# A change to a kernel

A Trainium2 kernel in raw Bass. Each change is traced through the code before it is run; then its result is given, and at the end why.

## The inputs

From the reference program:

~~~python
kernel_name = 'mk_macaron_d1_jaxref_r8_30e8dd'
_drawn_inputs = setup_inputs
def setup_inputs(seed: int=0):
    np.random.seed(seed)
    _w = jnp.asarray
    def _L0_attn_setup():
        import jax, jax.numpy as jnp
        import numpy as np
        B, T, D = (4, 256, 128)
        NUM_HEADS, HEAD_DIM = (16, 64)
        ROPE_THETA = 10000.0
        def precompute_freqs_cis(dim, max_seq_len, theta=10000.0):
            inv_freq = 1.0 / theta ** (jnp.arange(0, dim, 2, dtype=jnp.float32) / dim)
            freqs = jnp.outer(jnp.arange(max_seq_len, dtype=jnp.float32), inv_freq)
            return (jnp.cos(freqs), jnp.sin(freqs))
        def apply_rotary_emb(x, cos, sin):
            c = cos[None, None, :, :]
            s = sin[None, None, :, :]
            x1, x2 = jnp.split(x.astype(jnp.float32), 2, axis=-1)
            return jnp.concatenate([x1 * c - x2 * s, x1 * s + x2 * c], axis=-1).astype(x.dtype)
        key = jax.random.key(seed)
        ks = jax.random.split(key, 5)
        scale = 1.0 / np.sqrt(D)
        return {'x': jax.random.normal(ks[0], (B, T, D), dtype=jnp.float32), 'wq': jax.random.normal(ks[1], (NUM_HEADS * HEAD_DIM, D), dtype=jnp.float32) * scale, 'wk': jax.random.normal(ks[2], (NUM_HEADS * HEAD_DIM, D), dtype=jnp.float32) * scale, 'wv': jax.random.normal(ks[3], (NUM_HEADS * HEAD_DIM, D), dtype=jnp.float32) * scale, 'wo': jax.random.normal(ks[4], (D, NUM_HEADS * HEAD_DIM), dtype=jnp.float32) * scale}
    _L0_attn_in = _L0_attn_setup()
    def _L0_ffn_setup():
        import jax, jax.numpy as jnp
        import numpy as np
        DIM = 128
        HIDDEN = 384
        SCALE = 1.0 / 127.0
        def _dequant(w_int, dtype):
            return w_int.astype(dtype) * jnp.asarray(SCALE, dtype)
        key = jax.random.key(seed)
        k_x, k_g, k_u, k_d = jax.random.split(key, 4)
        x = jax.random.normal(k_x, (4, 256, DIM), dtype=jnp.float32)
        w_gate = jax.random.randint(k_g, (HIDDEN, DIM), -127, 128, dtype=jnp.int32)
        w_up = jax.random.randint(k_u, (HIDDEN, DIM), -127, 128, dtype=jnp.int32)
        w_down = jax.random.randint(k_d, (DIM, HIDDEN), -127, 128, dtype=jnp.int32)
        return {'x': x, 'w_gate': w_gate, 'w_up': w_up, 'w_down': w_down}
    _L0_ffn_in = _L0_ffn_setup()
    _d = {'L0_attn_x': _L0_attn_in['x'], 'L0_attn_wq': _L0_attn_in['wq'], 'L0_attn_wk': _L0_attn_in['wk'], 'L0_attn_wv': _L0_attn_in['wv'], 'L0_attn_wo': _L0_attn_in['wo'], 'L0_ffn_w_gate': _L0_ffn_in['w_gate'], 'L0_ffn_w_up': _L0_ffn_in['w_up'], 'L0_ffn_w_down': _L0_ffn_in['w_down']}
    _x0 = _d['L0_attn_x']
    _d['L0_attn_x'] = jax.random.normal(jax.random.fold_in(jax.random.key(seed), 1), (4, 1024, 128), dtype=_x0.dtype)
    del _x0
    return _d
def setup_inputs(seed=0):
    import zlib
    import numpy as np
    out = dict(_drawn_inputs(seed))
    spreads = {}
    factors = {'L0_attn_wq': 8.0, 'L0_attn_wk': 8.0, 'L0_attn_wv': 8.0, 'L0_attn_wo': 8.0}
    for name, (base, spread) in spreads.items():
        noise = np.random.default_rng([zlib.crc32(name.encode()), seed]).standard_normal(out[name].shape)
        drawn = base * np.exp(spread * noise) if base else spread * noise
        out[name] = jnp.asarray(drawn.astype(out[name].dtype))
    for name, factor in factors.items():
        out[name] = (out[name] * factor).astype(out[name].dtype)
    return out
~~~

## The kernel

This version passes the check below. Parts that the changes do not touch are left out, as marked.

~~~python
import concourse.bass as bass
from concourse import mybir
from collections import namedtuple
from contextlib import ExitStack
F32 = mybir.dt.float32
F32R = mybir.dt.float32r
BF16 = mybir.dt.bfloat16
INT32 = mybir.dt.int32
ACT = mybir.ActivationFunctionType
ALU = mybir.AluOpType
AX = mybir.AxisListType
BATCH, SEQ, DIM = 4, 1024, 128
HEADS, HEAD_DIM, HIDDEN = 16, 64, 384
# ... lines 14 to 18 left out
P = 128
CHUNK = 512
N_CHUNKS = TOKENS // CHUNK
FF_TILES = HIDDEN // P
PAIRS = HEADS // 2
ALL_PAIRS = BATCH * PAIRS
BLOCKS = SEQ // P
HALF = HEAD_DIM // 2
# ... lines 27 to 29 left out
def some(count):
    return not isinstance(count, int) or count > 0
def settle(engine):
    engine.nop(nofuse=True)
# ... lines 34 to 38 left out
def macaron_half(nc, tag, x, x_arrived, x_rest_arrived, weights, mean_of, eps_col, mem_a, mem_b, banks, xn_out,
                 x_out, stored, ahead):
    (gate_high, gate_low), (up_high, up_low), w_down = weights
    with ExitStack() as ctx:
        def sem(name):
            return ctx.enter_context(nc.semaphore(f"{tag}_{name}"))
        def sb(name, shape, dt=F32):
            return ctx.enter_context(nc.sbuf_tensor(f"{tag}_{name}", shape, dt))
# ... lines 47 to 56 left out
        high_done, low_done = sem("high_done"), sem("low_done")
# ... lines 58 to 70 left out
        def cols(c):
# ... lines 72 to 80 left out
        with nc.Block() as block:
# ... lines 82 to 295 left out
            def _(sp):
                def body(i):
                    for u in range(2):
                        c = 2 * i + u
                        if norm_b:
                            sp.wait_ge(xn_b_low_done, c + 1)
                            sp.dma_start(xn_out[:, :, cols(c)], xn_b_parts[u][:].bitcast(F32)).then_inc(stored[u], 16)
                        else:
                            sp.wait_ge(x_done, c + 1)
                            sp.dma_start(x_out[:, cols(c)], x[:, cols(c)]).then_inc(stored[u], 16)
                if norm_b:
                    for n in range(PAIRS // 2):
                        sp.wait_ge(w_low_done, n + 1)
                        for pair in (2 * n, 2 * n + 1):
                            sp.dma_start(ahead.w_out[pair], w_parts[:, pair, :, :].bitcast(F32)).then_inc(w_stored, 16)
                body(0)
                if norm_b:
                    sp.wait_ge(w_stored, 16 * PAIRS)
                    for u in range(2):
                        sp.wait_ge(stored[u], 16)
                    sp.dma_start(ahead.w_qk[:].bitcast(F32), ahead.w_out[0][:, :, 0:256]).then_inc(ahead.qk_loaded, 16)
                    sp.dma_start(ahead.w_v[:].bitcast(F32), ahead.w_out[0][:, :, 256:512]).then_inc(ahead.v_loaded, 16)
                    sp.dma_start(ahead.xn_cur[:].bitcast(F32), xn_out[:, :, 0:SEQ]).then_inc(ahead.xn_loaded, 16)
# ... lines 319 to 323 left out
def attention(nc, x, xn_dram, xn_stored, wo_pairs, ahead_of, cos, sin, tables_arrived, constants,
              probs_mem, v_stage, banks):
    ones64, tri_mask, ident, ident16, mask16 = constants
# ... lines 327 to 329 left out
    with ctx:
        def sb(name, shape, dt=F32):
            return ctx.enter_context(nc.sbuf_tensor(name, shape, dt))
# ... lines 333 to 354 stand in the diff
        probs = probs_mem[:].rearrange("p (s h c) -> p s h c", s=4, h=2)
# ... lines 356 to 388 stand in the diff
        def proj_unit(p2, u, n):
            return 12 * p2 + 8 * u + n + 1
        def v_unit(quad, n):
            return 12 * quad + 4 + n + 1
        def sums_through(p, s):
# ... lines 394 to 409 stand in the diff
                        pe.wait_ge(xn_loaded, 16 * (p2 + 1))
                freed = proj_unit(p2, u, 0 if ahead else n) - 1
                if some(freed):
                    pe.wait_ge(proj_free, freed)
                out = (ahead_banks[n] if ahead else proj_bank)[:]
                w, xs = slice(t * P, (t + 1) * P), slice(c * CHUNK, (c + 1) * CHUNK)
                nc.tensor.matmul(out, w_qk[:, 0, w], xn_cur[:, 0, xs], start=True, stop=False)
                nc.tensor.matmul(out, w_qk[:, 0, w], xn_cur[:, 1, xs], start=False, stop=False)
                nc.tensor.matmul(out, w_qk[:, 1, w], xn_cur[:, 0, xs], start=False, stop=True).then_inc(proj_full, 1)
# ... lines 419 to 445 stand in the diff
                if some(2 * NS * p + 2 * s + h - 1):
                    pe.wait_ge(probs_done, 2 * NS * p + 2 * s + h - 1)
                nc.tensor.matmul(scores[h][:, x0:], k_hh[u][h][:, j * P:(j + 1) * P], q_hl[u][h][:, q], start=True, stop=False)
                if s in DIAG:
                    nc.tensor.matmul(scores[h][:, x0:x0 + P], ident16[:], mask16[:], start=False, stop=False)
                nc.tensor.matmul(scores[h][:, x0:], k_l1[u][h][:, j * P:(j + 1) * P], q_hm[u][h][:, q], start=False,
                                 stop=True).then_inc(scores_full, 1)
            def times_v(p, u, s):
                c, j = STEPS[s]
                x0 = first_col(s)
                if j == 0:
                    if some(2 * (p - 1) + c + 1):
                        pe.wait_ge(head_done, 2 * (p - 1) + c + 1)
                pe.wait_ge(probs_done, 2 * NS * p + 2 * s + 2)
                for h in range(2):
                    last = nc.tensor.matmul(out_bank[c][HEAD_DIM * h:HEAD_DIM * (h + 1), x0:],
                                            v_cur[:, u, j, HEAD_DIM * h:HEAD_DIM * (h + 1)], probs[:, s % SLOTS, h, x0:],
                                            start=(j == 0), stop=(s == LAST[c]))
                last.then_inc(out_step, 1)
            def sum_probs(p, c):
                pe.wait_ge(sum_step, sums_through(p, LAST[c]))
# ... lines 467 to 473 stand in the diff
                if c == 0:
                    pe.wait_ge(wo_loaded[u], 16 * (i + 1))
                pe.wait_ge(head_done, 2 * p + c + 1)
                pe.wait_ge(norm_free, 4 * p + 2 * c + 1)
                nc.tensor.matmul(norm_bank[:], wo_cur[:, u, :], head_out[:, c, :], start=True, stop=True).then_inc(norm_full, 1)
            def pair(i, u, first, last):
                p = 2 * i + u
                has_prev, has_next, has_next2 = not (first and u == 0), not (last and u == 1), not last
                for s in range(NS):
# ... lines 483 to 494 stand in the diff
                        times_v(p - 1, 1 - u, s - LAG + NS)
                    if s == 2 and has_prev:
                        sum_probs(p - 1, 1)
# ... lines 498 to 525 stand in the diff
                for u in range(2):
                    pair(i, u, False, False)
# ... lines 528 to 531 left out
            sum_probs(ALL_PAIRS - 1, 1)
# ... lines 533 to 557 stand in the diff
                    if some(copied0):
                        act.wait_ge(v_copied[0], copied0)
                    if some(copied1):
                        act.wait_ge(v_copied[1], copied1)
                nc.scalar.activation(v_stage[:, 2 * n:2 * n + 2, :], proj_bank[:].rearrange("p (b d) -> p b d", b=2),
                                     ACT.Copy).then_inc(proj_free, 1)
# ... lines 564 to 573 left out
            def invert(p, c):
                act.wait_ge(norm_full, 4 * p + 2 * c + 1)
                if some(2 * p + c):
                    act.wait_ge(inv_done, 2 * p + c)
                nc.scalar.activation(ln_sum[:], norm_bank[:], ACT.Ln).then_inc(norm_free, 1)
                act.wait_ge(norm_free, 4 * p + 2 * c + 1)
                if some(2 * (p - 1) + c + 1):
                    act.wait_ge(head_done, 2 * (p - 1) + c + 1)
                nc.scalar.activation(inv_sum[:, c, :], ln_sum[:], ACT.Exp, scale=-1.0).then_inc(inv_done, 1)
            def pair(i, u, first, last):
                p = 2 * i + u
                has_prev, has_next2 = not (first and u == 0), not last
# ... lines 586 to 610 stand in the diff
                for u in range(2):
# ... lines 612 to 614 left out
            invert(ALL_PAIRS - 1, 1)
# ... lines 616 to 662 stand in the diff
                dve.wait_ge(out_step, NS * p + LAST[c] + 1)
                if some(4 * (p - 1) + 2 * c + 2):
                    dve.wait_ge(norm_full, 4 * (p - 1) + 2 * c + 2)
                nc.vector.tensor_tensor(head_out[:, c, :], out_bank[c][:], inv_sum[:, c, :], ALU.mult).then_inc(head_done, 1)
            def add_to_x(p, batch, c):
                dve.wait_ge(norm_full, 4 * p + 2 * c + 2)
                cols = bass.ds(batch * SEQ + c * CHUNK, CHUNK)
                nc.vector.tensor_tensor(x[:, cols], norm_bank[:], x[:, cols], ALU.add).then_inc(norm_free, 1)
            def pair(i, u, first, last):
# ... lines 672 to 709 stand in the diff
                for u in range(2):
# ... lines 711 to 713 left out
            normalise(ALL_PAIRS - 1, 1)
# ... lines 715 to 726 stand in the diff
                if (c, j) == (1, 0):
                    return
                pool.wait_ge(probs_done, 2 * NS * p + 2 * s + 2)
                if j == 0 or (c, j) == (1, 1):
                    if some(4 * (p - 1) + 2 * c + 1):
# ... lines 732 to 734 left out
                if (c, j) == (0, 0):
# ... lines 736 to 742 stand in the diff
                        last = nc.gpsimd.tensor_tensor(acc[:, x0:], probs[:, (s - 1) % SLOTS, h, x0:], new, ALU.add)
                    else:
                        last = nc.gpsimd.tensor_tensor(acc[:, x0:], acc[:, x0:], new, ALU.add)
                last.then_inc(sum_step, 1)
# ... lines 747 to 762 stand in the diff
                for u in range(2):
# ... lines 764 to 767 left out
        def _(sp):
            def load_qk(w_index):
                sp.dma_start(w_qk[:].bitcast(F32), w_split[w_index][:, :, 0:256]).then_inc(qk_loaded, 16)
            def load_v_and_xn(w_index, batch):
                sp.dma_start(w_v[:].bitcast(F32), w_split[w_index][:, :, 256:512]).then_inc(v_loaded, 16)
# ... lines 773 to 805 stand in the diff
                    load_wo(1 - u, (2 * i + u + 1) % PAIRS)
# ... lines 807 to 826 stand in the diff
                for u in range(2):
# ... lines 828 to 832 left out
def macaron(nc, x_t, w_gate_t, w_up_t, w_down_t, w_qkv, wo_pairs, cos_d, sin_d, y_t):
    xn_dram = nc.dram_tensor("xn_scratch", [P, 2, TOKENS], F32, kind="Internal").ap()
    w_split = nc.dram_tensor("w_scratch", [PAIRS, P, 2, 512], F32, kind="Internal").ap()
    ctx = ExitStack()
    with ctx:
        def sb(name, shape, dt=F32):
            return ctx.enter_context(nc.sbuf_tensor(name, shape, dt))
# ... lines 840 to 842 left out
        cos, sin = sb("cos", [P, SEQ]), sb("sin", [P, SEQ])
        split_weights = [[sb(f"w_{n}_{part}", [P, HIDDEN], F32R) for part in ("high", "low")] for n in ("gate", "up")]
        w_down = sb("w_down", [P, FF_TILES, DIM])
        mean_of, eps_col = sb("mean_of", [P, P]), sb("eps_col", [P, 1])
        ones64, tri_mask, ident = sb("ones64", [P, HEAD_DIM]), sb("tri_mask", [P, CHUNK]), sb("ident", [P, P])
# ... lines 848 to 852 left out
        def sem(name):
            return ctx.enter_context(nc.semaphore(name))
        x_arrived, x_rest_arrived, tables_arrived = sem("x_arrived"), sem("x_rest_arrived"), sem("tables_arrived")
        w_arrived, qk_loaded, v_loaded, xn_loaded = (sem(n) for n in ("w_arrived", "qk_loaded", "v_loaded", "xn_loaded"))
        first_half = ctx.enter_context(ExitStack())
        w_plain = first_half.enter_context(nc.sbuf_tensor("w_plain", [P, PAIRS, 512], F32))
        ahead = Ahead(w_plain, w_arrived, w_split, w_qk, w_v, xn_cur, qk_loaded, v_loaded, xn_loaded)
        xn_stored, x_stored = ([sem(f"{n}_stored{u}") for u in range(2)] for n in ("xn", "x"))
        with ExitStack() as setup:
# ... lines 862 to 864 left out
            constants = setup.enter_context(nc.semaphore("constants"))
            dequantised, high_done, low_done = (setup.enter_context(nc.semaphore(n)) for n in (
                "dequantised", "w_high_done", "w_low_done"))
            with nc.Block() as block:
# ... lines 869 to 881 left out
                def _(dve):
# ... lines 883 to 889 left out
                    for n in range(2):
# ... lines 891 to 893 left out
                        high, low = split_weights[n]
                        nc.vector.tensor_copy(high[:], w_float[n][:]).then_inc(high_done, 1)
                        dve.wait_ge(high_done, n + 1)
                        nc.vector.tensor_tensor(low[:], w_float[n][:], high[:].bitcast(F32), ALU.subtract).then_inc(low_done, 1)
                    dve.wait_ge(arrived[2], 16)
                    nc.vector.tensor_scalar(w_down[:].rearrange("p k d -> p (k d)"), w_int[2][:], DEQUANT, None,
                                            ALU.mult).then_inc(dequantised, 1)
# ... lines 901 to 921 left out
        attention(nc, x, xn_dram, xn_stored, wo_pairs, ahead, cos, sin, tables_arrived,
                  (ones64, tri_mask, ident, ident16, mask16), shared_a, v_stage, banks)
        macaron_half(nc, "second", x, None, None, weights, mean_of, eps_col, mem_a, mem_b, banks, None, y_t,
                     x_stored, None)
def kernel(L0_attn_x, L0_attn_wq, L0_attn_wk, L0_attn_wv, L0_attn_wo, L0_ffn_w_gate, L0_ffn_w_up, L0_ffn_w_down):
    import numpy as np
    import concourse.bacc as bacc
# ... lines 929 to 935 stand in the diff
    angles = np.outer(inv_freq, np.arange(SEQ, dtype=np.float32)).astype(np.float32)
    c, s = np.cos(angles).astype(np.float32), np.sin(angles).astype(np.float32)
    arrays = {
        "x_t": np.ascontiguousarray(np.asarray(L0_attn_x).reshape(TOKENS, DIM).T),
# ... lines 940 to 951 stand in the diff
    r = run_bass_kernel_spmd(nc, [arrays], core_ids=[0])
    return np.asarray(r.results[0]["y_t"]).T.reshape(BATCH, SEQ, DIM)
~~~

## The check

Each version is built for the chip and then run in the instruction-level simulator with its race detector on. The run must end, and the outputs must be finite and agree with the reference within bounds. A version can fail by a data race, a semaphore race, a deadlock, NaN or inf, wrong values, a read of memory that it has not written, or a refusal by the build. The simulator fills memory that was never written with NaN and refuses most reads of bytes that still belong to an earlier tile.

## Change 1, to the kernel above

~~~diff
--- before.py
+++ after.py
@@ -333,22 +333,19 @@
         def sem(name):
             return ctx.enter_context(nc.semaphore(name))
         wo_cur = sb("wo_cur", [P, 2, DIM])
-        high = [[sb(f"high_{t}{u}", [P, SEQ], F32R) for t in "qk"] for u in range(2)]
-        low = [[sb(f"low_{t}{u}", [P, SEQ], F32R) for t in "qk"] for u in range(2)]
+        parts = [sb(f"parts{u}", [P, 2, 2, SEQ], F32R) for u in range(2)]
         k_hh = [[sb(f"k_hh{u}{h}", [P, SEQ], F32R) for h in range(2)] for u in range(2)]
         q_hl = [[sb(f"q_hl{u}{h}", [P, SEQ], F32R) for h in range(2)] for u in range(2)]
         k_l1 = [[sb(f"k_l1{u}{h}", [HEAD_DIM + 1, SEQ], F32R) for h in range(2)] for u in range(2)]
         q_hm = [[sb(f"q_hm{u}{h}", [HEAD_DIM + 1, SEQ], F32R) for h in range(2)] for u in range(2)]
         v_cur = sb("v_cur", [P, 2, BLOCKS, P])
-        swapped = sb("swapped", [P, CHUNK])
-        t_cos = sb("t_cos", [P, CHUNK])
-        t_sin = sb("t_sin", [P, CHUNK])
-        rotated = sb("rotated", [P, CHUNK])
+        terms = sb("terms", [P, 4, CHUNK])
+        rotated = sb("rotated", [P, 2, CHUNK])
         max_scratch = sb("max_scratch", [P, CHUNK])
-        max_left = sb("max_left", [P, 2 * BLOCKS])
-        max_all = sb("max_all", [P, 2 * BLOCKS])
-        neg_max_rows = sb("neg_max_rows", [2 * BLOCKS, P], F32R)
-        psum_p = [[sb(f"psum_p{c}{h}", [P, CHUNK]) for h in range(2)] for c in range(2)]
+        max_left = sb("max_left", [P, BLOCKS])
+        max_all = [sb(f"max_all{c}", [P, P]) for c in range(2)]
+        neg_max_rows = [sb(f"neg_max_rows{c}", [BLOCKS, P], F32R) for c in range(2)]
+        psum_p = sb("psum_p", [P, 2, 2, CHUNK])
         ln_sum = sb("ln_sum", [P, CHUNK])
         inv_sum = sb("inv_sum", [P, 2, CHUNK])
         head_out = sb("head_out", [P, 2, CHUNK])
@@ -356,33 +353,38 @@
         scores, out_bank = banks[0:2], banks[2:4]
         max_bank, proj_bank, norm_bank = banks[4:6], banks[6], banks[7]
         ahead_banks = banks[0:4]
-        swapped_of, rotated_of = (swapped, inv_sum[:, 0, :]), (rotated, inv_sum[:, 1, :])
-        t_cos_of, t_sin_of = (t_cos, head_out[:, 0, :]), (t_sin, head_out[:, 1, :])
-        ones_done = sem("ones_done")
+        terms_of = (terms[:], psum_p[:].rearrange("p c h n -> p (c h) n"))
+        rotated_of = (rotated[:], head_out[:])
+        ones_done, zeros_done = sem("ones_done"), sem("zeros_done")
         wo_loaded = [sem(f"wo_loaded{u}") for u in range(2)]
-        filled = [sem(f"filled{u}") for u in range(2)]
+        filled_qk = [[sem(f"filled_qk{u}{c}") for c in range(2)] for u in range(2)]
+        filled_low = [sem(f"filled_low{u}") for u in range(2)]
+        max_sent = [[sem(f"max_sent{u}{c}") for c in range(2)] for u in range(2)]
         v_copied = [sem(f"v_copied{u}") for u in range(2)]
         proj_full, proj_free = sem("proj_full"), sem("proj_free")
-        swap_done, rope_done, add_done = sem("swap_done"), sem("rope_done"), sem("add_done")
-        high_done, split_done = sem("high_done"), sem("split_done")
+        add_done, high_done, split_done = sem("add_done"), sem("high_done"), sem("split_done")
         max_full, max_free = sem("max_full"), sem("max_free")
         max_ready = sem("max_ready")
         scores_full, probs_done = sem("scores_full"), sem("probs_done")
         out_step, sum_step = sem("out_step"), sem("sum_step")
         norm_full, norm_free = sem("norm_full"), sem("norm_free")
-        ln_sum_done, inv_done, head_done = sem("ln_sum_done"), sem("inv_done"), sem("head_done")
+        inv_done, head_done = sem("inv_done"), sem("head_done")
         STEPS = [(0, j) for j in (0, 1, 3, 2)] + [(1, j) for j in (0, 1, 7, 2, 6, 3, 5, 4)]
         LAST = [3, 11]
         NS = len(STEPS)
         DIAG = [s for s, (c, j) in enumerate(STEPS) if j >= 4 * c]
         SUMS = [s for s, (c, j) in enumerate(STEPS) if (c, j) != (1, 0)]
-        MAX_TILES = [(h, i, c) for h in range(2) for i in range(BLOCKS) for c in range(i // 4 + 1)]
-        NT = len(MAX_TILES) + 1
-        TILES_OF_STEP = [2, 4, 2, 4, 2, 4, 2, 4, 0, 0, 0, 0]
-        FIRST_TILE = [sum(TILES_OF_STEP[:s]) for s in range(len(STEPS))]
         LAG = 2
         SLOTS = 4
-        N_FILL = 16 * 14
+        MAX_UNITS = ([(0, h, i, 0) for h in range(2) for i in range(4)] + [(0, None, None, None)] +
+                     [(1, h, i, k) for h in range(2) for i in range(4, 8) for k in range(2)] + [(1, None, None, None)])
+        NT = len(MAX_UNITS)
+        ROWS_UNIT = [8, NT - 1]
+        MAX_AHEAD = {4: (0, 1), 5: (2, 3), 6: (5, 6), 7: (8, 9), 8: (11, 12), 9: (15, 16), 10: (18, 19), 11: (22, 23)}
+        MAX_BEHIND = {5: (4,), 6: (7,), 7: (10,), 8: (13, 14), 9: (17,), 10: (20, 21), 11: (24,)}
+        N_QK, N_LOW, N_SENT = 16 * 8, 16 * 4, 16 * 2
+        PROJ_AT = {0: 0, 1: 1, 2: 2, 3: 3}
+        V_AT = {(0, 5): 0, (0, 7): 1, (0, 9): 2, (0, 11): 3}
         def first_col(s):
             c, j = STEPS[s]
             return max(0, P * (j - 4 * c))
@@ -394,16 +396,11 @@
             return len(SUMS) * p + len([t for t in SUMS if t <= s])
         def sums_before(p, s, back):
             return sums_through(p, s - back) if s >= back else sums_through(p - 1, s - back + NS)
-        PROJ_AT = {1: 0, 3: 1, 5: 2, 7: 3}
-        ROPE_AT = {s + 1: n for s, n in PROJ_AT.items()}
-        HIGH_AT = {s + 2: n for s, n in PROJ_AT.items()}
-        SPLIT_AT = {s + 3: n for s, n in PROJ_AT.items()}
-        V_AT = {(0, 9): 0, (0, 10): 1, (0, 11): 2, (1, 0): 3}
         block = ctx.enter_context(nc.Block())
         @block.tensor
         def _(pe):
             def project(p2, u, n, ahead=False):
-                t, c = divmod(n, 2)
+                c, t = divmod(n, 2)
                 if n == 0:
                     pe.wait_ge(qk_loaded, 16 * (2 * p2 + u + 1))
                     if u == 0:
@@ -419,27 +416,29 @@
             def project_v(quad, n):
                 if n == 0:
                     pe.wait_ge(v_loaded, 16 * (quad + 1))
-                if some(v_unit(quad, n) - 1):
-                    pe.wait_ge(proj_free, v_unit(quad, n) - 1)
+                pe.wait_ge(proj_free, v_unit(quad, n) - 1)
                 for b in range(2):
                     out, keys = proj_bank[:, 256 * b:256 * (b + 1)], slice((2 * n + b) * P, (2 * n + b + 1) * P)
                     nc.tensor.matmul(out, xn_cur[:, 0, keys], w_v[:, 0, :], start=True, stop=False)
                     nc.tensor.matmul(out, xn_cur[:, 0, keys], w_v[:, 1, :], start=False, stop=False)
                     last = nc.tensor.matmul(out, xn_cur[:, 1, keys], w_v[:, 0, :], start=False, stop=True)
                 last.then_inc(proj_full, 1)
-            def max_tile(p, u, k):
-                h, i, c = MAX_TILES[k]
-                w = CHUNK if c < i // 4 else P * (i % 4 + 1)
-                if some(NT * p + k - 1 + (k == 0)):
-                    pe.wait_ge(max_free, NT * p + k - 1 + (k == 0))
-                rows = slice(HEAD_DIM * h, HEAD_DIM * (h + 1))
-                nc.tensor.matmul(max_bank[k % 2][:, 0:w], high[u][0][rows, i * P:(i + 1) * P],
-                                 high[u][1][rows, c * CHUNK:c * CHUNK + w], start=True, stop=True).then_inc(max_full, 1)
-            def max_to_rows(p):
-                pe.wait_ge(max_ready, p + 1)
-                pe.wait_ge(max_free, NT * p + NT - 2)
-                nc.tensor.matmul(max_bank[0][0:2 * BLOCKS, 0:P], max_all[:], ident[:], start=True, stop=True).then_inc(max_full, 1)
-            def score(p, u, s, h):
+            def max_unit(p, i, u, k):
+                c, h, q, keys = MAX_UNITS[k]
+                if k in (0, ROWS_UNIT[0] + 1):
+                    pe.wait_ge(filled_qk[u][c], N_QK * (i + 1))
+                if k in ROWS_UNIT:
+                    pe.wait_ge(max_free, NT * p + k)
+                    if c == 1:
+                        pe.wait_ge(max_ready, p + 1)
+                    nc.tensor.transpose(max_bank[k % 2][:, 0:P], max_all[c][:], ident[:]).then_inc(max_full, 1)
+                else:
+                    if some(NT * p + k - 1):
+                        pe.wait_ge(max_free, NT * p + k - 1)
+                    w = CHUNK if keys < c else P * (q % 4 + 1)
+                    nc.tensor.matmul(max_bank[k % 2][:, 0:w], q_hl[u][h][:, q * P:(q + 1) * P],
+                                     k_hh[u][h][:, keys * CHUNK:keys * CHUNK + w], start=True, stop=True).then_inc(max_full, 1)
+            def score(p, i, u, s, h):
                 c, j = STEPS[s]
                 x0 = first_col(s)
                 q = slice(c * CHUNK + x0, (c + 1) * CHUNK)
@@ -467,7 +466,7 @@
                 if some(4 * p + 2 * c):
                     pe.wait_ge(norm_free, 4 * p + 2 * c)
                 for h in range(2):
-                    last = nc.tensor.matmul(norm_bank[HEAD_DIM * h:HEAD_DIM * (h + 1), :], ones64[:], psum_p[c][h][:],
+                    last = nc.tensor.matmul(norm_bank[HEAD_DIM * h:HEAD_DIM * (h + 1), :], ones64[:], psum_p[:, c, h, :],
                                             start=True, stop=True)
                 last.then_inc(norm_full, 1)
             def project_out(p, i, u, c):
@@ -483,12 +482,24 @@
                     if s == 0:
                         if first:
                             pe.wait_ge(ones_done, 4)
-                        pe.wait_ge(filled[u], N_FILL * (i + 1))
+                        pe.wait_ge(filled_low[u], N_LOW * (i + 1))
                         pe.wait_ge(v_copied[u], 16 * (i + 1))
-                    if s == 0 and has_next:
-                        pe.wait_ge(split_done, 4 * (p + 2))
+                        pe.wait_ge(max_sent[u][0], N_SENT * (i + 1))
+                    if s == 4:
+                        pe.wait_ge(max_sent[u][1], N_SENT * (i + 1))
                     for h in range(2):
-                        score(p, u, s, h)
+                        score(p, i, u, s, h)
+                    if s == 1 and has_prev:
+                        max_unit(p, i, u, ROWS_UNIT[1])
+                    if s in PROJ_AT and has_next2:
+                        project(i + 1, u, PROJ_AT[s])
+                    if has_next:
+                        for k in MAX_AHEAD.get(s, ()):
+                            max_unit(p + 1, i + u, 1 - u, k)
+                    if s == 4 and has_prev:
+                        project_out(p - 1, i - 1 + u, 1 - u, 1)
+                    if s == 8:
+                        project_out(p, i, u, 0)
                     if s >= LAG:
                         times_v(p, u, s - LAG)
                     elif has_prev:
@@ -498,28 +509,19 @@
                     if s == 6:
                         sum_probs(p, 0)
                     if has_next:
-                        for k in range(TILES_OF_STEP[s]):
-                            max_tile(p + 1, 1 - u, FIRST_TILE[s] + k)
-                    if s in PROJ_AT and has_next2:
-                        project(i + 1, u, PROJ_AT[s])
-                    if s == 4 and has_prev:
-                        project_out(p - 1, i - 1 + u, 1 - u, 1)
-                    if s == 8:
-                        project_out(p, i, u, 0)
+                        for k in MAX_BEHIND.get(s, ()):
+                            max_unit(p + 1, i + u, 1 - u, k)
                     if (u, s) in V_AT and has_next2:
                         project_v(i + 1, V_AT[u, s])
-                    if s == 8 and has_next:
-                        max_to_rows(p + 1)
             for n in range(4):
                 project(0, 0, n, ahead=True)
-            pe.wait_ge(split_done, 4)
-            for k in range(NT - 1):
-                max_tile(0, 0, k)
-                if k % 3 == 1 and k < 12:
-                    project_v(0, k // 3)
-                elif k % 3 == 1:
-                    project(0, 1, k // 3 - 4, ahead=True)
-            max_to_rows(0)
+            for n in range(4):
+                project_v(0, n)
+            for n in range(4):
+                project(0, 1, n, ahead=True)
+            pe.wait_ge(zeros_done, 2)
+            for k in range(NT):
+                max_unit(0, 0, 0, k)
             for u in range(2):
                 pair(0, u, True, False)
             with pe.Fori(1, ALL_PAIRS // 2 - 1) as i:
@@ -533,25 +535,18 @@
             project_out(ALL_PAIRS - 1, ALL_PAIRS // 2 - 1, 1, 1)
         @block.scalar
         def _(act):
-            def swap(p2, u, n, ahead=False):
-                act.wait_ge(proj_full, proj_unit(p2, u, n))
-                used = 4 * (2 * p2 + u) + n - ahead
-                if some(used):
-                    act.wait_ge(rope_done, used)
-                bank = ahead_banks[n] if ahead else proj_bank
-                for g in range(4):
-                    src = slice(HALF * (g ^ 1), HALF * (g ^ 1) + HALF)
-                    last = nc.scalar.activation(swapped_of[ahead and n % 2][HALF * g:HALF * (g + 1), :], bank[src, :], ACT.Copy)
-                last.then_inc(swap_done, 1)
-            def round_high(p2, u, n, ahead=False):
-                t, c = divmod(n, 2)
-                m = 4 * (2 * p2 + u) + n
-                if n == 0:
-                    if some(N_FILL * p2):
-                        act.wait_ge(filled[u], N_FILL * p2)
-                act.wait_ge(add_done, m + 1)
-                nc.scalar.activation(high[u][t][:, c * CHUNK:(c + 1) * CHUNK], rotated_of[ahead and n % 2][:],
-                                     ACT.Copy).then_inc(high_done, 1)
+            def round_high(p2, u, c, ahead=False):
+                m = 4 * (2 * p2 + u) + 2 * c
+                b = ahead and c
+                if c == 0:
+                    if some(N_QK * p2):
+                        act.wait_ge(filled_qk[u][0], N_QK * p2)
+                        act.wait_ge(filled_qk[u][1], N_QK * p2)
+                        act.wait_ge(filled_low[u], N_LOW * p2)
+                for t in range(2):
+                    act.wait_ge(add_done, m + t + 1)
+                    nc.scalar.activation(parts[u][:, 0, t, c * CHUNK:(c + 1) * CHUNK], rotated_of[b][:, t, :],
+                                         ACT.Copy).then_inc(high_done, 1)
             def keep_v(quad, n, copied0, copied1):
                 act.wait_ge(proj_full, v_unit(quad, n))
                 if n == 0:
@@ -586,25 +581,22 @@
                 for s in range(NS):
                     for h in range(2):
                         exponentials(p, s, h)
-                    if s in HIGH_AT and has_next2:
-                        round_high(i + 1, u, HIGH_AT[s])
-                    if s in PROJ_AT and has_next2:
-                        swap(i + 1, u, PROJ_AT[s])
+                    if s == 3 and has_next2:
+                        round_high(i + 1, u, 0)
+                    if s == 5 and has_next2:
+                        round_high(i + 1, u, 1)
                     if s == 2 and has_prev:
                         invert(p - 1, 1)
                     if s == 6:
                         invert(p, 0)
                     if (u, s) in V_AT and has_next2:
                         keep_v(i + 1, V_AT[u, s], 16 * (i + 1), 16 * (i + 1))
-            for u in range(2):
-                for n in range(5):
-                    if n < 4:
-                        swap(0, u, n, ahead=True)
-                    if n > 0:
-                        round_high(0, u, n - 1, ahead=True)
-                if u == 0:
-                    for n in range(4):
-                        keep_v(0, n, 0, 0)
+            for c in range(2):
+                round_high(0, 0, c, ahead=True)
+            for n in range(4):
+                keep_v(0, n, 0, 0)
+            for c in range(2):
+                round_high(0, 1, c, ahead=True)
             for u in range(2):
                 pair(0, u, True, False)
             with act.Fori(1, ALL_PAIRS // 2 - 1) as i:
@@ -616,47 +608,49 @@
         @block.vector
         def _(dve):
             def rope(p2, u, n, ahead=False):
-                c, b = n % 2, ahead and n % 2
+                c, t = divmod(n, 2)
                 m = 4 * (2 * p2 + u) + n
-                dve.wait_ge(swap_done, m + 1)
-                if some(m - ahead):
-                    dve.wait_ge(add_done, m - ahead)
+                b = ahead and c
+                cols = slice(c * CHUNK, (c + 1) * CHUNK)
+                dve.wait_ge(proj_full, proj_unit(p2, u, n))
+                used = m - t - (2 if ahead else 0)
+                if some(used):
+                    dve.wait_ge(add_done, used)
                 bank = ahead_banks[n] if ahead else proj_bank
-                nc.vector.tensor_tensor(t_cos_of[b][:], bank[:], cos[:, c * CHUNK:(c + 1) * CHUNK], ALU.mult).then_inc(proj_free, 1)
-                nc.vector.tensor_tensor(t_sin_of[b][:], swapped_of[b][:], sin[:, c * CHUNK:(c + 1) * CHUNK],
-                                        ALU.mult).then_inc(rope_done, 1)
-            def split(p2, u, n, ahead=False):
-                t, c = divmod(n, 2)
-                m = 4 * (2 * p2 + u) + n
+                by_cos, by_sin = (0, 2) if t == 0 else (3, 1)
+                nc.vector.tensor_tensor(terms_of[b][:, by_cos, :], bank[:], cos[:, cols], ALU.mult)
+                nc.vector.tensor_tensor(terms_of[b][:, by_sin, :], bank[:], sin[:, cols], ALU.mult).then_inc(proj_free, 1)
+            def split(p2, u, c, ahead=False):
+                m = 4 * (2 * p2 + u) + 2 * c
                 cols = slice(c * CHUNK, (c + 1) * CHUNK)
-                rotated = rotated_of[ahead and n % 2]
-                dve.wait_ge(high_done, m + 1)
-                nc.vector.tensor_tensor(low[u][t][:, cols], rotated[:], high[u][t][:, cols].bitcast(F32),
-                                        ALU.subtract).then_inc(split_done, 1)
+                for t in range(2):
+                    dve.wait_ge(high_done, m + t + 1)
+                    nc.vector.tensor_tensor(parts[u][:, 1, t, cols], rotated_of[ahead and c][:, t, :],
+                                            parts[u][:, 0, t, cols].bitcast(F32), ALU.subtract).then_inc(split_done, 1)
             def max_of(p, k):
-                h, i, c = MAX_TILES[k]
+                c, h, q, keys = MAX_UNITS[k]
                 dve.wait_ge(max_full, NT * p + k + 1)
-                col = slice(BLOCKS * h + i, BLOCKS * h + i + 1)
-                if c < i // 4:
+                col = slice(4 * h + q % 4, 4 * h + q % 4 + 1)
+                if keys < c:
                     nc.vector.reduce_max(max_left[:, col], max_bank[k % 2][:], AX.X).then_inc(max_free, 1)
                 else:
-                    w = P * (i % 4 + 1)
-                    if k:
+                    w = P * (q % 4 + 1)
+                    if some(NT * p + k):
                         dve.wait_ge(max_free, NT * p + k)
                     settle(dve)
                     nc.vector.tensor_tensor_reduce(out=max_scratch[:, 0:w], in0=max_bank[k % 2][:, 0:w],
                                                    in1=tri_mask[:, CHUNK - w:], scale=1.0, scalar=-3e38, op0=ALU.add,
-                                                   op1=ALU.max, accum_out=max_all[:, col]).then_inc(max_free, 1)
+                                                   op1=ALU.max, accum_out=max_all[c][:, col]).then_inc(max_free, 1)
             def join_max(p):
                 dve.wait_ge(max_free, NT * p + NT - 1)
-                both = max_all[:].rearrange("p (h i) -> p h i", h=2)[:, :, 4:]
-                left = max_left[:].rearrange("p (h i) -> p h i", h=2)[:, :, 4:]
-                nc.vector.tensor_tensor(both, both, left, ALU.max).then_inc(max_ready, 1)
-            def negate_rows(p, i, u):
-                dve.wait_ge(max_full, NT * p + NT)
-                if some(N_FILL * (i + u)):
-                    dve.wait_ge(filled[1 - u], N_FILL * (i + u))
-                nc.vector.tensor_scalar(neg_max_rows[:], max_bank[0][0:2 * BLOCKS, 0:P], -1.0, None,
+                nc.vector.tensor_tensor(max_all[1][:, 0:BLOCKS], max_all[1][:, 0:BLOCKS], max_left[:],
+                                        ALU.max).then_inc(max_ready, 1)
+            def negate_rows(p, i, u, c):
+                k = ROWS_UNIT[c]
+                dve.wait_ge(max_full, NT * p + k + 1)
+                if some(N_SENT * (i - 1 + u)):
+                    dve.wait_ge(max_sent[1 - u][c], N_SENT * (i + u))
+                nc.vector.tensor_scalar(neg_max_rows[c][:], max_bank[k % 2][0:BLOCKS, 0:P], -1.0, None,
                                         ALU.mult).then_inc(max_free, 1)
             def normalise(p, c):
                 dve.wait_ge(inv_done, 2 * p + c + 1)
@@ -672,38 +666,51 @@
                 p = 2 * i + u
                 has_prev, has_next, has_next2 = not (first and u == 0), not (last and u == 1), not last
                 for s in range(NS):
+                    if s == 1 and has_prev:
+                        join_max(p)
+                        negate_rows(p, i, u, 1)
+                    if s in PROJ_AT and has_next2:
+                        rope(i + 1, u, PROJ_AT[s])
                     if has_next:
-                        for k in range(TILES_OF_STEP[s]):
-                            max_of(p + 1, FIRST_TILE[s] + k)
-                    if s == 8 and has_next:
-                        join_max(p + 1)
-                    if s == 9 and has_next:
-                        negate_rows(p + 1, i + u, 1 - u)
+                        for k in MAX_AHEAD.get(s, ()):
+                            if k == ROWS_UNIT[0]:
+                                negate_rows(p + 1, i + u, 1 - u, 0)
+                            else:
+                                max_of(p + 1, k)
                     if s == 3 and has_prev:
                         normalise(p - 1, 1)
+                    if s == 3 and has_next2:
+                        split(i + 1, u, 0)
+                    if s == 5 and has_prev:
+                        add_to_x(p - 1, (2 * i + u - 1) // PAIRS, 1)
+                    if s == 5 and has_next2:
+                        split(i + 1, u, 1)
                     if s == 7:
                         normalise(p, 0)
-                    if s in SPLIT_AT and has_next2:
-                        split(i + 1, u, SPLIT_AT[s])
-                    if s in ROPE_AT and has_next2:
-                        rope(i + 1, u, ROPE_AT[s])
-                    if s == 5 and has_prev:
-                        add_to_x(p - 1, (2 * i + u - 1) // PAIRS, 1)
                     if s == 9:
                         add_to_x(p, i // (PAIRS // 2), 0)
+                    if has_next:
+                        for k in MAX_BEHIND.get(s, ()):
+                            max_of(p + 1, k)
             def rotate_ahead(u):
-                rope(0, u, 0, ahead=True)
-                for n in range(1, 4):
+                for n in range(4):
                     rope(0, u, n, ahead=True)
-                    split(0, u, n - 1, ahead=True)
-                split(0, u, 3, ahead=True)
+                    if n == 2:
+                        split(0, u, 0, ahead=True)
+                split(0, u, 1, ahead=True)
+            for c in range(2):
+                nc.vector.memset(max_all[c][:], 0.0).then_inc(zeros_done, 1)
             dve.wait_ge(tables_arrived, 32)
             rotate_ahead(0)
-            for k in range(NT - 1):
-                max_of(0, k)
-            join_max(0)
-            negate_rows(0, 0, 0)
             rotate_ahead(1)
+            dve.wait_ge(zeros_done, 2)
+            for k in range(NT):
+                if k == ROWS_UNIT[1]:
+                    join_max(0)
+                if k in ROWS_UNIT:
+                    negate_rows(0, 0, 0, MAX_UNITS[k][0])
+                else:
+                    max_of(0, k)
             for u in range(2):
                 pair(0, u, True, False)
             with dve.Fori(1, ALL_PAIRS // 2 - 1) as i:
@@ -715,12 +722,16 @@
             add_to_x(ALL_PAIRS - 1, BATCH - 1, 1)
         @block.gpsimd
         def _(pool):
-            def add_terms(p2, u, n, ahead=False):
-                m, b = 4 * (2 * p2 + u) + n, ahead and n % 2
-                pool.wait_ge(rope_done, m + 1)
-                if some(m - ahead):
-                    pool.wait_ge(split_done, m - ahead)
-                nc.gpsimd.tensor_tensor(rotated_of[b][:], t_cos_of[b][:], t_sin_of[b][:], ALU.add).then_inc(add_done, 1)
+            def add_terms(p2, u, c, ahead=False):
+                m, b = 4 * (2 * p2 + u) + 2 * c, ahead and c
+                for t in range(2):
+                    pool.wait_ge(proj_free, proj_unit(p2, u, 2 * c + 1))
+                    used = m + t - (2 if ahead else 0)
+                    if some(used):
+                        pool.wait_ge(split_done, used)
+                    settle(pool)
+                    nc.gpsimd.tensor_tensor(rotated_of[b][:, t, :], terms_of[b][:, 2 * t, :], terms_of[b][:, 2 * t + 1, :],
+                                            ALU.subtract if t == 0 else ALU.add).then_inc(add_done, 1)
             def add_probs(p, s):
                 c, j = STEPS[s]
                 x0 = first_col(s)
@@ -736,7 +747,7 @@
                     settle(pool)
                 for h in range(2):
                     new = probs[:, s % SLOTS, h, x0:]
-                    acc = psum_p[c][h]
+                    acc = psum_p[:, c, h, :]
                     if (c, j) == (0, 0):
                         last = nc.gpsimd.tensor_copy(acc[:, 0:P], new[:, 0:P])
                     elif j == 1:
@@ -747,16 +758,18 @@
             def pair(i, u, last):
                 p = 2 * i + u
                 for s in range(NS):
-                    if s in ROPE_AT and not last:
-                        add_terms(i + 1, u, ROPE_AT[s])
+                    if s == 2 and not last:
+                        add_terms(i + 1, u, 0)
+                    if s == 4 and not last:
+                        add_terms(i + 1, u, 1)
                     add_probs(p, s)
             for u in range(2):
                 for h in range(2):
                     nc.gpsimd.memset(k_l1[u][h][HEAD_DIM:HEAD_DIM + 1, :].bitcast(F32), 1.0).then_inc(ones_done, 1)
             pool.wait_ge(ones_done, 4)
             for u in range(2):
-                for n in range(4):
-                    add_terms(0, u, n, ahead=True)
+                for c in range(2):
+                    add_terms(0, u, c, ahead=True)
             for u in range(2):
                 pair(0, u, False)
             with pool.Fori(1, ALL_PAIRS // 2 - 1) as i:
@@ -773,33 +786,48 @@
                 sp.dma_start(xn_cur[:].bitcast(F32), xn_dram[:, :, bass.ds(batch * SEQ, SEQ)]).then_inc(xn_loaded, 16)
             def load_wo(u, w_index):
                 sp.dma_start(wo_cur[:, u, :], wo_pairs[w_index]).then_inc(wo_loaded[u], 16)
-            def fill(p, u):
-                (qh, kh), (ql, kl) = high[u], low[u]
+            def rows_of(u, head, part, cols):
+                rows = slice(HALF * head, HALF * (head + 1))
+                return parts[u][rows, part, :, cols].bitcast(F32)
+            def fill_qk(u, c):
+                cols = slice(c * CHUNK, (c + 1) * CHUNK)
+                for h in range(2):
+                    for part in range(2):
+                        to = slice(HEAD_DIM * part, HEAD_DIM * (part + 1))
+                        sp.dma_start(q_hl[u][h][to, cols].bitcast(F32), rows_of(u, h, part, cols)).then_inc(filled_qk[u][c], 16)
+                        sp.dma_start(k_hh[u][h][to, cols].bitcast(F32), rows_of(u, 2 + h, 0, cols)).then_inc(filled_qk[u][c], 16)
+            def fill_low(u):
+                cols = slice(0, SEQ)
+                for h in range(2):
+                    sp.dma_start(k_l1[u][h][0:HEAD_DIM, :].bitcast(F32), rows_of(u, 2 + h, 1, cols)).then_inc(filled_low[u], 16)
+                    sp.dma_start(q_hm[u][h][0:HEAD_DIM, :].bitcast(F32), rows_of(u, h, 0, cols)).then_inc(filled_low[u], 16)
+            def may_fill(p):
                 sp.wait_ge(split_done, 4 * p + 4)
                 settle(sp)
                 if some(2 * NS * (p - 1)):
                     sp.wait_ge(scores_full, 2 * NS * (p - 1))
-                for h in range(2):
-                    rows = slice(HEAD_DIM * h, HEAD_DIM * (h + 1))
-                    for dst, src in ((k_hh[u][h][0:HEAD_DIM, :], kh), (k_hh[u][h][HEAD_DIM:P, :], kh),
-                                     (q_hl[u][h][0:HEAD_DIM, :], qh), (q_hl[u][h][HEAD_DIM:P, :], ql),
-                                     (k_l1[u][h][0:HEAD_DIM, :], kl), (q_hm[u][h][0:HEAD_DIM, :], qh)):
-                        sp.dma_start(dst.bitcast(F32), src[rows, :].bitcast(F32)).then_inc(filled[u], 16)
             def copy_v(p, quad, u):
                 sp.wait_ge(proj_free, v_unit(quad, 3))
                 settle(sp)
                 if some(NS * (p - 1)):
                     sp.wait_ge(out_step, NS * (p - 1))
                 sp.dma_start(v_cur[:, u, :, :], v_stage[:, :, u * P:(u + 1) * P]).then_inc(v_copied[u], 16)
-            def send_max(p, u):
-                sp.wait_ge(max_free, NT * (p + 1))
+            def send_max(p, u, c):
+                sp.wait_ge(max_free, NT * p + ROWS_UNIT[c] + 1)
                 for h in range(2):
-                    sp.dma_start(q_hm[u][h][HEAD_DIM:HEAD_DIM + 1, :].bitcast(F32),
-                                 neg_max_rows[BLOCKS * h:BLOCKS * (h + 1), :].bitcast(F32)).then_inc(filled[u], 16)
+                    sp.dma_start(q_hm[u][h][HEAD_DIM:HEAD_DIM + 1, c * CHUNK:(c + 1) * CHUNK].bitcast(F32),
+                                 neg_max_rows[c][4 * h:4 * (h + 1), :].bitcast(F32)).then_inc(max_sent[u][c], 16)
             def pair(i, u, first, last):
                 p = 2 * i + u
-                if not (last and u == 1):
-                    fill(p + 1, 1 - u)
+                has_next = not (last and u == 1)
+                if has_next:
+                    may_fill(p + 1)
+                    fill_qk(1 - u, 0)
+                if not (first and u == 0):
+                    send_max(p, u, 1)
+                if has_next:
+                    fill_qk(1 - u, 1)
+                    fill_low(1 - u)
                     copy_v(p + 1, i + u, 1 - u)
                     if not (first and u == 0):
                         sp.wait_ge(norm_full, 4 * (p - 1) + 4)
@@ -807,20 +835,24 @@
                     if not (last or (last is None and u == 1)):
                         sp.wait_ge(proj_full, proj_unit(i + 1, u, 3))
                         load_qk((2 * i + u + 3) % PAIRS)
-                    send_max(p + 1, 1 - u)
                     if u == 1 and not (last or last is None):
                         load_v_and_xn((2 * i + 4) % PAIRS, (2 * i + 4) // PAIRS)
+                    send_max(p + 1, 1 - u, 0)
             load_wo(0, 0)
             sp.wait_ge(proj_full, proj_unit(0, 0, 3))
             load_qk(1)
-            fill(0, 0)
+            may_fill(0)
+            for c in range(2):
+                fill_qk(0, c)
+            fill_low(0)
             copy_v(0, 0, 0)
-            send_max(0, 0)
             for u in range(2):
                 sp.wait_ge(xn_stored[u], 16 * N_CHUNKS // 2)
             sp.wait_ge(proj_full, proj_unit(0, 1, 3))
             load_qk(2)
             load_v_and_xn(2, 0)
+            for c in range(2):
+                send_max(0, 0, c)
             for u in range(2):
                 pair(0, u, True, False)
             with sp.Fori(1, ALL_PAIRS // 2 - 2) as i:
@@ -929,7 +961,8 @@
     from concourse.bass_utils import run_bass_kernel_spmd
     def per_pair(w, heads):
         return np.asarray(w).reshape(-1, heads * HEAD_DIM, DIM).transpose(0, 2, 1)
-    wq, wk = per_pair(L0_attn_wq, 2), per_pair(L0_attn_wk, 2)
+    wq, wk = (np.asarray(w).reshape(PAIRS, 2, 2, HALF, DIM) for w in (L0_attn_wq, L0_attn_wk))
+    wqk = np.stack([wq, wk], axis=1).transpose(0, 5, 3, 1, 2, 4).reshape(PAIRS, DIM, 4 * HEAD_DIM)
     wv = np.repeat(per_pair(L0_attn_wv, 4), 2, axis=0)
     w_down = np.asarray(L0_ffn_w_down).T.reshape(FF_TILES, P, DIM).transpose(1, 0, 2).reshape(P, HIDDEN)
     inv_freq = (np.float32(1.0) / np.float32(ROPE_THETA) ** (np.arange(0, HEAD_DIM, 2, dtype=np.float32) / np.float32(HEAD_DIM)))
@@ -940,12 +973,12 @@
         "w_gate_t": np.ascontiguousarray(np.asarray(L0_ffn_w_gate).T),
         "w_up_t": np.ascontiguousarray(np.asarray(L0_ffn_w_up).T),
         "w_down_t": np.ascontiguousarray(w_down),
-        "w_qkv": np.ascontiguousarray(np.concatenate([wq, wk, wv], axis=2).transpose(1, 0, 2)),
+        "w_qkv": np.ascontiguousarray(np.concatenate([wqk, wv], axis=2).transpose(1, 0, 2)),
         "wo_pairs": np.ascontiguousarray(np.asarray(L0_attn_wo).T.reshape(PAIRS, P, DIM)),
         "cos_d": np.ascontiguousarray(np.concatenate([c, c, c, c])),
-        "sin_d": np.ascontiguousarray(np.concatenate([-s, s, -s, s])),
+        "sin_d": np.ascontiguousarray(np.concatenate([s, s, s, s])),
     }
-    nc = bacc.Bacc("TRN2", target_bir_lowering=False, num_devices=1)
+    nc = bacc.Bacc("TRN2", target_bir_lowering=False, num_devices=1, dynamic_dma_scratch_size=1024)
     args = [nc.dram_tensor(n, a.shape, mybir.dt.from_np(a.dtype), kind="ExternalInput").ap() for n, a in arrays.items()]
     y_t = nc.dram_tensor("y_t", [P, TOKENS], F32, kind="ExternalOutput").ap()
     macaron(nc, *args, y_t)
~~~

### Trace

1. Hunks in order.
   - Buffers: `high`/`low` become `parts[u]` [P,2,2,SEQ]. `swapped`, `t_cos` and `t_sin` become `terms` [P,4,512]. `rotated` doubles, `max_all` and `neg_max_rows` split by c, and `psum_p` becomes one tensor.
   - Semaphores: `filled` splits into `filled_qk`, `filled_low` and `max_sent`. `zeros_done` is new; `swap_done` and `rope_done` go.
   - Tables: `MAX_UNITS`, `MAX_AHEAD`, `MAX_BEHIND`, `PROJ_AT` and `V_AT`.
   - PE: `project` order, `max_unit` with transposes, and new waits in `pair`.
   - ACT: `swap` goes; `round_high` works per c.
   - DVE: `rope`, `split`, `max_of`, `negate_rows`, and their places in `pair`.
   - Pool: `add_terms` works per c with two t.
   - SP: `fill_qk`, `fill_low`, `send_max` per c, and a new order.
   - Host: weight layout, sin signs, and `dynamic_dma_scratch_size=1024`.

2. Space. `parts` is 2 × 16 KiB, equal to the old eight tensors of 4 KiB. `terms` adds 2 KiB, `rotated` 2 KiB, and the `max_all` pair and `neg_max_rows` about 1.4 KiB. Growth is about 5.4 KiB per partition. The Trainium skill puts the descriptor scratch at 16 KiB per partition for SWDGE, and the new argument asks for a smaller one. The full sum cannot be formed from the printed lines; nothing here points to an overflow.

3. Layout. `transpose(0, 5, 3, 1, 2, 4)` puts the columns as half, q/k, head, 32. `w = slice(t * P, ...)` therefore selects a half, with rows q0, q1, k0, k1. `by_cos, by_sin = (0, 2) if t == 0 else (3, 1)` gives terms0 − terms1 = x1·cos − x2·sin and terms2 + terms3 = x1·sin + x2·cos. Both are right with an unsigned sin table. `rows_of` yields [32,2,512] into 64 rows: the head dim is interleaved alike for q and k, so the contraction is unchanged.

4. Fill counts. `fill_qk` issues 2 × 2 × 2 = 8 DMAs, matching `N_QK = 16 * 8`. `fill_low` issues 4 and `send_max` 2. All three constants agree.

5. Max units. There are 8 + 1 + 16 + 1 = 26, so `ROWS_UNIT = [8, 25]`. The AHEAD/BEHIND steps emit 0 to 24 in order, and 25 comes at s = 1 of the next pair, on PE and DVE alike. Unit k waits `max_free` at NT*p + k − 1, which is the release of unit k − 2 on the same bank; 26 is even, so parity carries over. `max_all` columns past 8 are zeroed under `zeros_done` before the transpose reads them.

6. Is `some(N_SENT * (i - 1 + u))` a lost wait? For p = 1 (i = 0, u = 1) the guard is 0 and the wait on `max_sent[0][c]` is skipped. `negate_rows(1, 0, 1, 0)` first waits for `max_full` of unit 8, which PE issues at s = 7 of pair 0, after its own `max_sent[0][0]` wait at s = 0 and `max_sent[0][1]` wait at s = 4. For c = 1, unit 25 comes later still. The p = 2, c = 0 case has PE's wait on `max_sent[1][0]` at s = 0 of pair 1. The overwrite stays ordered.

7. Prologue, u = 0. `rope` has used = −2, −2, 0, 0, so no waits on `add_done`. `add_terms` c = 0 has used = −2, −1; c = 1 has 0, 1. That last one needs one split. DVE runs `split(0, 0, 0)` after rope n = 2 and before rope n = 3, and its inputs come from c = 0 adds that have already gone. It resolves.

8. Prologue, u = 1. `rope` waits `add_done` 2, 2, 4, 4. The adds wait `split_done` 2, 3 for c = 0 and 4, 5 for c = 1. Split 5 is (u = 1, c = 0, t = 0), which DVE issues after rope n = 2. Rope n = 2 needs only `add_done` 4, all from u = 0. The prologue ends with add_done = 8, high_done = 8, split_done = 8.

9. First steady pair: p = 0, i = 0, u = 0, p2 = 1, base m = 8, ahead False. DVE at s = 0 and s = 1 runs rope n = 0 and 1, each with used = 8, satisfied. `proj_free` then reaches proj_unit(1,0,1) = 14.

10. Pool at s = 2 runs `add_terms(1, 0, 0)`. `used = m + t - (2 if ahead else 0)`. For t = 0, `split_done` ≥ 8 is satisfied and `add_done` becomes 9. For t = 1, `split_done` ≥ 9 is required.

11. Who supplies split 9? Only `split(i + 1, u, 0)`, which DVE's `pair` issues under `if s == 3 and has_next2`. Its own data condition, `high_done` ≥ 9, can be met: ACT's first `round_high` needs `add_done` 9.

12. What precedes it on DVE? At s = 2, `rope(1, 0, 2)`: m = 10, t = 0, so `dve.wait_ge(add_done, 10)`. Add 10 is exactly the t = 1 add Pool is holding. Pool waits for split 9, DVE reaches split 9 only after rope n = 2, and rope n = 2 waits for add 10. VectorE is one in-order queue, so the split cannot move ahead.

13. Could another increment break the circle? `add_done` is raised only in `add_terms` and `split_done` only in `split`, among printed lines. The left-out stretches in `pair` and its call sites are loop openings and tails; both `pair(0, u, ...)` calls on DVE and Pool are printed, with `last` False. The prologue survived because its offset of 2 pointed at an older buffer; with a single buffer in steady state, t = 1 asks for a split of the same chunk.

14. The rest of the SP order, briefly. Pair p does fill c0, send c1, fill c1, low, copy_v, loads, send c0. PE's waits at s = 0, 4 and 7 match that order, so no second cycle appears there.

15. Weighing: DVE and Pool block each other at step 2 of the first attention pair on every schedule, before any possible value or race finding in the later loop. The forecast is a deadlock.

Verdict before the run: it deadlocks (chance of passing: 4 in 100).

### Result

The version deadlocked.

~~~text
DeadlockException: Deadlock detected!
simulate(): machine quiescent with 22 timeline(s) still parked — deadlock:
  Core 0: PL waits for DVE, DVE waits for PL.
  The program has branches, so an instruction said to be still to come may never run.
  Core 0: PL is stuck at I-4628 (EventSemaphore, just before kernel.py:733): split_done (Sem165) is 8 and must be >= 9. DVE I-3739 (TensorTensor, kernel.py:628) would add 1, but comes 5 instructions after I-3732, where DVE is stuck; 15 more instructions would add to it.
  Core 0: DVE is stuck at I-3732 (TensorTensor, kernel.py:621
~~~

## Trying a fix

Step 12 found this: the message's PL, holding at `split_done` 8 of 9, is the t = 1 add, and DVE's stuck I-3732 is likely rope n = 2; its cut line names no semaphore. The repair must drop `+ t`: earlier chunks' splits, `m`, already free `rotated`.

~~~diff
--- before.py
+++ after.py
@@ -727,5 +727,5 @@
                 for t in range(2):
                     pool.wait_ge(proj_free, proj_unit(p2, u, 2 * c + 1))
-                    used = m + t - (2 if ahead else 0)
+                    used = m - (2 if ahead else 0)
                     if some(used):
                         pool.wait_ge(split_done, used)
~~~

Both adds of the first steady chunk need 8 splits, so `add_done` reaches 10 and rope n = 2 proceeds. The second chunk needs 10, issued by DVE at s = 3. In the prologue the count `m - 2` still covers the splits that read the same buffer one u earlier, so no overwrite becomes early. No space changes. The remaining risk is a fault in the later pairs that the deadlock hid; the printed waits show none. Chance of passing: 82 in 100.

The patched version passed the check.

The run confirms that the wait cycle is gone and that the deadlock hid no second fault that the simulator finds; the patched version was not run on a chip. The patch cures the fault and keeps the whole change. "must drop `+ t`" is too strong: `m + t - 1` asks for `m` at `t` = 1 and would also break the cycle. At `t` = 0 the patched wait stays at least one count above the last reader of that half.

## Why change 1 failed

The rule comes from the code: half `t` of `rotated` was last read by the previous chunk's split `t`, which is count `m + t - 1`. With two buffers in the prologue, and for the first chunk after it, it is `m + t - 3`. Any count above `m` is a split of the chunk still being added. Before the change each unit had one add, and its wait, `m - ahead`, reached only earlier units.

A chip would hang too (not run): the Trainium skill's PSUM page calls the VectorE and GpSimdE queues strict FIFO, so neither wait could be passed.

The trace in hindsight. The forecast was right, and steps 10 to 12 decided it.

Step 5 is false for two units. "Unit k waits `max_free` at NT*p + k − 1" does not hold for units 8 and 25, which run `pe.wait_ge(max_free, NT * p + k)`, the release of unit k − 1. That wait is stricter, so the conclusion stands.

In step 3 the shape [32,2,512] holds only for `fill_qk`. `fill_low` passes `cols = slice(0, SEQ)`, so there `rows_of` yields [32,2,1024]; the conclusion about the contraction stands.

The patched version, which differs only in the `used` line, settles the space doubt of step 2, the skipped `max_sent` waits of step 6 and the SP order of step 14 for the simulator. Step 13 drew on left-out stretches, read as loop openings and tails.

To carry over. When a change makes one engine handle a chunk in parts with a buffer each, recount each wait that guards the reuse of a buffer so that it covers the last reader of that same part, and check that the instruction supplying the count does not stand behind one that waits for the waiter.
